# A change to a kernel

A Trainium2 kernel in raw Bass. Each change is traced through the code before it is run; then its result is given, and at the end why.

## The inputs

From the reference program:

~~~python
kernel_name = 'mk_adaln_d2_jaxref_r4_6a6db6'
~~~

The reference program's inputs, by name, type and shape:

~~~text
L0_attn_x: float32 [4, 1024, 256]
L0_attn_Wk: float32 [4, 128, 256]
L0_attn_Wq: float32 [4, 128, 256]
L0_attn_Wv: float32 [4, 128, 256]
L0_attn_W_out: float32 [256, 512]
L0_attn_b_out: float32 [256]
L0_ffn_weight: float32 [256, 256]
L0_ffn_bias: float32 [256]
L0_c: float32 [4, 256]
L0_wmod: float32 [256, 1536]
L1_attn_in_proj_w: float32 [256, 1024]
L1_attn_conv_w: float32 [512, 1, 4]
L1_attn_conv_b: float32 [512]
L1_attn_x_proj_w: float32 [512, 33]
L1_attn_dt_proj_w: float32 [1, 512]
L1_attn_dt_proj_b: float32 [512]
L1_attn_A_log: float32 [512, 16]
L1_attn_D_param: float32 [512]
L1_attn_c_proj_w: float32 [512, 256]
L1_ffn_wf: float32 [256, 256]
L1_ffn_uf: float32 [256, 256]
L1_ffn_bf: float32 [256]
L1_ffn_wi: float32 [256, 256]
L1_ffn_ui: float32 [256, 256]
L1_ffn_bi: float32 [256]
L1_ffn_wc: float32 [256, 256]
L1_ffn_uc: float32 [256, 256]
L1_ffn_bc: float32 [256]
L1_ffn_wo: float32 [256, 256]
L1_ffn_uo: float32 [256, 256]
L1_ffn_bo: float32 [256]
L1_ffn_in_c: float32 [256]
L1_c: float32 [4, 256]
L1_wmod: float32 [256, 1536]
~~~

## The kernel

This version passes the check below. Parts that the changes do not touch are left out, as marked.

~~~python
from contextlib import ExitStack, contextmanager
import concourse.bass as bass
from concourse import mybir
F32 = mybir.dt.float32
BF16 = mybir.dt.bfloat16
I32 = mybir.dt.int32
ALU = mybir.AluOpType
ACT = mybir.ActivationFunctionType
AX = mybir.AxisListType
P = 128
B, T, E = 4, 1024, 256
KE = E // P
J = T // P
HEADS = 4
DILATION = [1, 2, 4, 8]
DV = 128
NORM = DV ** -0.5
DI, NS = 512, 16
KD = DI // P
TAPS = 4
BLOCK = 32
HALF = 512
EPS = 1e-5
NEG = -1e30
ROWVECS = [(0, 2), (0, 3), (0, 4), (0, 5), (1, 2), (1, 5)]
GA0, SB0, CB0, GB0, GA1, GB1 = range(6)
COLVECS = [(0, 0, 1), (1, 0, 1), (1, 3, 4)]
PER_BATCH = {'pe': 222, 'act': 194, 'dve': 334, 'pool': 75, 'rows': 1, 'load': 2, 'rowload': 1, 'store': 2}
PER_SCAN = {"pe": 8, "act": 6, "dve": 8, "pool": 4}
class Mark:
    def __init__(self, line, const, batch, scan):
        self.line, self.const, self.batch, self.scan = line, const, batch, scan
    def before(self, n):
        return Mark(self.line, self.const - n, self.batch, self.scan)
class Line:
    def __init__(self, clock, name, sem, step=1):
        self.clock, self.name, self.sem, self.step = clock, name, sem, step
        self.count = 0
        clock.lines.append(self)
    def tick(self, ins):
        ins.then_inc(self.sem, self.step)
        self.count += 1
        return self.now()
    def now(self):
        return Mark(self, self.count, self.clock.batch, self.clock.scan)
class Clock:
    def __init__(self, nc):
        self.nc, self.lines, self.batch, self.scan = nc, [], None, None
        self.idle, self.seen = {}, {}
    def value(self, mark):
        v = mark.const
        if mark.batch is not None:
            v = mark.batch * PER_BATCH[mark.line.name] + v
        if mark.scan is not None:
            v = mark.scan * PER_SCAN[mark.line.name] + v
        return v * mark.line.step
    def wait(self, eng, *marks, alone=False):
        waited = False
        for m in marks:
            if m is None:
                continue
            key = (eng.engine, m.line.name, m.batch is not None, m.scan is not None)
            if self.seen.get(key, -1) >= m.const:
                continue
            self.seen[key] = m.const
            eng.wait_ge(m.line.sem, self.value(m))
            waited = True
            if eng is self.nc.sync:
                eng.sem_inc(self.idle[eng.engine], 1)
        if alone and waited and eng is not self.nc.sync:
            eng.sem_inc(self.idle[eng.engine], 1)
    def enter(self, kind, reg):
        if kind == "batch":
            self.batch = reg
        else:
            self.scan = reg
    @contextmanager
    def loop(self, kind, n):
        start = {line: line.count for line in self.lines}
        per = PER_BATCH if kind == "batch" else PER_SCAN
        self.seen = {}
        with self.nc.Fori(0, n) as i:
# ... lines 83 to 90 left out
def build(nc, d):
    with ExitStack() as ctx:
        def sb(name, shape, dt=F32):
            return ctx.enter_context(nc.sbuf_tensor(name, shape, dt))
        def semaphore(name):
            return ctx.enter_context(nc.semaphore(name))
        clock = Clock(nc)
        wait, ds = clock.wait, bass.ds
        pe, act, dve, pool, sp = nc.tensor, nc.scalar, nc.vector, nc.gpsimd, nc.sync
        PE, AC, DV_, PO = (Line(clock, n, semaphore("done_" + n)) for n in ("pe", "act", "dve", "pool"))
        for eng, n in ((pe, "pe"), (act, "act"), (dve, "dve"), (pool, "pool"), (sp, "sp")):
            clock.idle[eng.engine] = semaphore("idle_" + n)
        def dma_line(name):
            return Line(clock, name, semaphore("dma_" + name), 16)
        ps = ctx.enter_context(nc.psum_tensor("ps", [P, 8, HALF], F32))
        def load(name, shape, src, line, queue=sp, dt=F32):
            t = sb(name, shape, dt)
            return t, line.tick(queue.dma_start(t[:], src))
# ... lines 109 to 118 left out
        GATES = ["f", "i", "c", "o"]
# ... lines 120 to 122 left out
        VEC = {"conv": 0, "convb": 16, "dtb": 20, "D": 24, "bf": 28, "bi": 30, "bc": 32, "c0": 34, "dtw": 36, "dtx": 40}
# ... lines 124 to 135 left out
        gbias = sb("gbias", [P, E])
        xres = sb("xres", [P, J, E])
        cT = sb("cT", [P, KE, T])
        norm = {c: (sb("stats" + c, [P, J, 6]), sb("mv" + c, [P, J, 2]), sb("veps" + c, [P, J]), sb("rstd" + c, [P, J]))
# ... lines 140 to 147 left out
        def carve(n):
            o = used[0]
            used[0] += n
            assert used[0] <= arena.shape[1], used[0]
            return arena[:, o:o + n]
        def rows_view(a):
            return a.rearrange("p (j e) -> p j e", e=E)
# ... lines 155 to 168 left out
        R = [ring[:, 2 * i * T:2 * (i + 1) * T] for i in range(5)]
# ... lines 170 to 181 left out
        mod_d = nc.dram_tensor("mod_scratch", (B, 6, E), F32).ap()
        px_d = nc.dram_tensor("px_scratch", (B, T, E), F32).ap()
        xr_d = nc.dram_tensor("xr_scratch", (B, T, E), F32).ap()
        m = {}
        wm = arena[:, 0:2 * KE * 6 * E].rearrange("p (l k c) -> p l k c", l=2, k=KE)
        cTin = sb("cTin", [P, 2, KE, B])
        w0.tick(sp.dma_start(cTin[:], d["cT"]))
        w0.tick(sp.dma_start(wm, d["wmod"]))
        wn = arena[:, 8192:8192 + 2 * E].rearrange("p (j e) -> p j e", e=E)
        w0.tick(sp.dma_start(wn, d["ffn_w"]))
        w0.tick(sp.dma_start(vecs[:, 0:44], d["vecs"]))
        w0.tick(sp.dma_start(negA[:], d["A_log"]))
        m["first"] = w0.now()
        for t, n in ((wqT, "wqT"), (wkT, "wkT"), (wvT, "wvT"), (woT, "woT")):
            w1.tick(act.dma_start(t[:], d[n]))
# ... lines 197 to 200 left out
        for g in GATES:
            w1.tick(act.dma_start(gw[g][:], d["w" + g]))
            w1.tick(act.dma_start(gu[g][:], d["u" + g]))
        m["weights"] = w1.now()
        z = PO.tick(pool.memset(identF[:], 0.0))
        z2 = PO.tick(pool.memset(pick[:], 0.0))
        PO.tick(pool.memset(neghalf[:], -0.5))
        wait(pool, z)
        idm = PO.tick(pool.affine_select(out=identF[:], in_=identF[:], compare_op=ALU.not_equal, fill=1.0, base=0,
                                         pattern=[[-1, P]], channel_multiplier=1))
        wait(pool, z2)
        for part in range(3):
            zp = PO.tick(pool.affine_select(out=pick[:, 0:2 * NS, :], in_=pick[:, 0:2 * NS, :], compare_op=ALU.not_equal, fill=1.0,
                                            base=-32 * part, pattern=[[-1, 2 * NS], [0, P]], channel_multiplier=1))
            wait(pool, zp)
        cp = None
        for h, dil in enumerate(DILATION):
            L = J // dil
            wait(pool, cp)
            k = PO.tick(pool.memset(maskf[:], 0.0))
            mk = maskf[:].rearrange("p (b l) -> p b l", l=L)
            for pattern, base, mult in (([[-L, P // L], [-1, L]], 0, 1), ([[L, P // L], [0, L]], L - 1, -1),
                                        ([[-L, P // L], [0, L]], 0, 1)):
                wait(pool, k)
                k = PO.tick(pool.affine_select(out=mk, in_=mk, compare_op=ALU.is_ge, fill=NEG, base=base,
                                               pattern=pattern, channel_multiplier=mult))
            wait(dve, k)
            cp = DV_.tick(dve.tensor_copy(masks[:, h, :], maskf[:]))
        wait(dve, idm)
        DV_.tick(dve.tensor_copy(identB[:], identF[:]))
        m["consts"] = (DV_.now(), PO.now())
        wait(act, m["first"])
        sc_ = AC.tick(act.activation(cTin[:], cTin[:], ACT.Silu))
# ... lines 234 to 247 left out
                                      wm[:, l, k, idx * E + kk * P:idx * E + (kk + 1) * P], cTin[:, l, k, :],
                                      start=(k == 0), stop=(k == KE - 1))
        pc = PE.tick(x)
        wait(dve, pr)
        r = DV_.tick(dve.tensor_copy(modr, ps[0:B, 0:3, :].rearrange("b n (v e) -> b (n v) e", e=E)))
        msgn = arena[0:B, 22000:22000 + 6 * E].rearrange("b (v e) -> b v e", e=E)
        wait(dve, r)
        s = DV_.tick(dve.tensor_scalar(msgn, modr, 0.0, 2.0, ALU.is_ge, ALU.mult))
        wait(dve, s)
        s = DV_.tick(dve.tensor_scalar(msgn, msgn, -1.0, None, ALU.add))
        wait(dve, s)
        s = DV_.tick(dve.tensor_scalar(modr[:, CB0, :], modr[:, CB0, :], 1.0, None, ALU.add))
        for v in (GA0, GB0, GA1, GB1):
            s = DV_.tick(dve.tensor_tensor(modr[:, v, :], modr[:, v, :], msgn[:, v, :], ALU.mult))
        wait(dve, s)
        for v in (GA0, GB0, GA1, GB1):
            s = DV_.tick(dve.scalar_tensor_tensor(modr[:, v, :], modr[:, v, :], 0.25, msgn[:, v, :], ALU.max, ALU.mult))
        wait(sp, s)
        md = st = dma_line("store")
        md.tick(sp.dma_start(mod_d, modr))
        wait(dve, pc)
        s = DV_.tick(dve.tensor_copy(modT[:].rearrange("p c b -> p (c b)"), ps[:, 3, 0:12 * B]))
        wait(dve, s)
        for v in range(3):
            s = DV_.tick(dve.tensor_scalar(modT[:, v * 4 + 2:v * 4 + 4, :], modT[:, v * 4 + 2:v * 4 + 4, :], 1.0, None, ALU.add))
        ea = AC.tick(act.activation(negA[:], negA[:], ACT.Exp))
        wait(dve, ea)
        DV_.tick(dve.tensor_scalar(negA[:], negA[:], -1.0, None, ALU.mult))
        wait(dve, m["first"])
        for k in range(KE):
            DV_.tick(dve.tensor_copy(cT[:, k, :], vecs[:, VEC["c0"] + k:VEC["c0"] + k + 1].broadcast_to([P, T])))
        for k in range(KD):
            DV_.tick(dve.tensor_copy(dtcol[:, k, :], vecs[:, VEC["dtx"] + k:VEC["dtx"] + k + 1].broadcast_to([P, P])))
        def quantise(src, out, nblk, scr, after, result):
            wait(dve, *after)
            a = DV_.tick(dve.tensor_reduce(amax[:, 0:nblk], src, AX.X, ALU.max, apply_absolute_value=True))
            wait(dve, a)
            a = DV_.tick(dve.tensor_scalar(qsc[:, 0:nblk], amax[:, 0:nblk], 1.0 / 7.5, 1e-30, ALU.mult, ALU.max))
            wait(dve, a)
            a = DV_.tick(dve.reciprocal(qinv[:, 0:nblk], qsc[:, 0:nblk]))
            yield
            sc_b = qsc[:, 0:nblk].unsqueeze(2).broadcast_to([P, nblk, BLOCK])
            inv_b = qinv[:, 0:nblk].unsqueeze(2).broadcast_to([P, nblk, BLOCK])
            wait(dve, a)
            a = DV_.tick(dve.tensor_tensor(src, src, inv_b, ALU.mult))
            yield
            wait(dve, a)
            a = DV_.tick(dve.tensor_scalar(scr.bitcast(I32), src.bitcast(I32), 0x7F800000, None, ALU.bitwise_and))
            wait(dve, a)
            a = DV_.tick(dve.tensor_scalar(scr, scr, 1.0, 1.5 * 2 ** 20, ALU.max, ALU.mult))
            yield
            wait(dve, a)
            a = DV_.tick(dve.tensor_tensor(out, src, scr, ALU.add))
            yield
            wait(dve, a)
            a = DV_.tick(dve.tensor_tensor(out, out, scr, ALU.subtract))
            yield
            wait(dve, a)
            result["done"] = DV_.tick(dve.tensor_tensor(out, out, sc_b, ALU.mult))
        def row_stats(chain, src, after):
            stats, mv, veps, rstd = norm[chain]
            wait(dve, *after)
            for j in range(J):
                a = DV_.tick(dve.bn_stats(stats[:, j, :], src[:, j, :]))
            wait(dve, a, alone=True)
            for j in range(J):
                a = DV_.tick(dve.bn_aggr(mv[:, j, :], stats[:, j, :]))
            wait(dve, a)
            a = DV_.tick(dve.tensor_scalar(veps[:], mv[:, :, 1], EPS, None, ALU.add))
            wait(pool, a, alone=True)
            return PO.tick(pool.tensor_tensor(rstd[:], veps[:], neghalf[:], ALU.pow))
        def ln_columns(chain, src, hn, dst, banks, layer, col, after, done):
            r = row_stats(chain, src, after)
            _, mv, _, rstd = norm[chain]
            yield
            wait(dve, r)
            marks = []
            for j in range(J):
                marks.append(DV_.tick(dve.tensor_scalar(hn[:, j, :], src[:, j, :], mv[:, j, 0:1], rstd[:, j:j + 1],
                                                        ALU.subtract, ALU.mult)))
            yield
            freed = [None] * len(banks)
            n = 0
            for jh in range(2):
                wait(pe, marks[4 * jh + 3], *after)
                for k in range(KE):
                    q = banks[n % len(banks)]
                    wait(pe, freed[n % len(banks)])
                    for jj in range(4):
                        x = pe.transpose(ps[:, q, jj * P:(jj + 1) * P], hn[:, jh * 4 + jj, k * P:(k + 1) * P], identF[:])
                    x = PE.tick(x)
                    wait(act, x)
                    out = dst[:, k, :].rearrange("e (p j) -> e j p", j=J)[:, jh * 4:(jh + 1) * 4, :]
                    mod_ = modTb[layer]
                    a = AC.tick(act.activation(out, ps[:, q, :].rearrange("e (j p) -> e j p", j=4), ACT.Identity,
                                               bias=mod_[:, col + k:col + k + 1], scale=mod_[:, col + 2 + k:col + 3 + k]))
                    freed[n % len(banks)] = a
                    n += 1
                    yield
            done["ln" + chain] = a
        def add_branch(gate, res, tmp, q, bank, mark, after):
            wait(dve, mark, *after)
            two = slice(2 * q, 2 * q + 2)
            a = DV_.tick(dve.tensor_tensor(tmp[:, two, :], ps[:, bank, :].rearrange("p (j e) -> p j e", j=2),
                                           gate.broadcast_to([P, 2, E]), ALU.mult))
            wait(dve, a)
            return a, DV_.tick(dve.tensor_tensor(res[:, two, :], res[:, two, :], tmp[:, two, :], ALU.add))
        def bias_to_residual(gate, which, res, after):
            wait(pool, *after, alone=True)
            a = PO.tick(pool.tensor_tensor(gbias[:], rowmod[:, gate, :], bias_rows[:, which, :], ALU.mult))
            wait(pool, a, alone=True)
            return PO.tick(pool.tensor_tensor(res, res, gbias[:].unsqueeze(1).broadcast_to([P, J, E]), ALU.add))
        def everything():
            return PE.now(), AC.now(), DV_.now(), PO.now()
        wqd = arena[:, 9000:9000 + 2 * E]
        wscr = arena[:, 10000:10000 + 2 * E]
        v32 = lambda a: a.rearrange("p (n b) -> p n b", b=BLOCK)
        qd = {}
        for _ in quantise(v32(arena[:, 8192:8192 + 2 * E]), v32(wqd), 2 * E // BLOCK, v32(wscr), (m["first"],), qd):
            pass
        wait(pe, qd["done"])
        for k in range(KE):
            for jo in range(2):
                x = pe.transpose(ps[:, 4, (k * 2 + jo) * P:(k * 2 + jo + 1) * P],
                                 wqd[:, jo * E + k * P:jo * E + (k + 1) * P], identF[:])
        x = PE.tick(x)
        wait(dve, x)
        DV_.tick(dve.tensor_copy(ffnT[:].rearrange("p k e -> p (k e)"), ps[:, 4, :]))
        for eng in (pe, act, dve, pool, sp):
            wait(eng, m["weights"], md.now(), PE.now(), AC.now(), DV_.now(), PO.now())
        lx, ld, lr = dma_line("rows"), dma_line("load"), dma_line("rowload")
        done = {}
        def load_rows(b, free):
            wait(sp, *free)
            lx.tick(sp.dma_start(xin, d["x"][ds(b, 1), :, :].rearrange("o (j p) e -> p (o j) e", p=P)))
        def chain_b(b, xfree):
            one = ds(b, 1)
            xloaded = lx.now()
            wait(sp, *xfree)
            ld.tick(sp.dma_start(xrow, d["x"][one, :, :].rearrange("o (p j) e -> p (o j) e", j=J)))
            ld.tick(sp.dma_start(rowmod[:], mod_d[one, 0:4, :].broadcast_to([P, 4, E])))
            loaded = ld.now()
            wait(dve, *xfree, alone=True)
            mt = DV_.tick(dve.tensor_copy(modTb[0][:], modT[:, 0:4, one].rearrange("p c o -> p (c o)")))
            wait(act, mt)
            yield
            yield from ln_columns("B", xin, hnB, hB, (0, 1, 2, 3), 0, 0, (xloaded, *xfree), done)
            bias0 = bias_to_residual(GA0, 0, xrow, (loaded,))
            q_ev = k_ev = e_ev = v_ev = att_ev = None
            wait(pe, done["lnB"])
            bankpair = lambda q, n: (ps[:, q, 0:n] if n <= HALF else ps[:, q:q + 2, :].rearrange("p a c -> p (a c)"))
            for h, dil in enumerate(DILATION):
                L = J // dil
                n = P * L
                src = [hB[:, k, 0:T:dil] for k in range(KE)]
                for w, bank, prev in ((wqT, 0, e_ev), (wkT, 2, att_ev)):
                    wait(pe, prev)
                    for c in range(0, n, HALF):
                        w_ = min(HALF, n)
                        for k in range(KE):
                            x = pe.matmul(ps[:, bank + c // HALF, 0:w_], w[:, h, k, :], src[k][:, c:c + w_],
                                          start=(k == 0), stop=(k == KE - 1))
                    if bank == 0:
                        qm = PE.tick(x)
                    else:
                        km = PE.tick(x)
                wait(act, qm)
                q_ev = AC.tick(act.activation(qT[:, 0:n], bankpair(0, n), ACT.Copy))
                wait(dve, km)
                k_ev = DV_.tick(dve.tensor_copy(kT[:, 0:n], bankpair(2, n)))
                yield
                wait(pe, v_ev)
                for g in range(L):
                    for k in range(KE):
                        x = pe.matmul(ps[:, 4 + g // 4, (g % 4) * P:(g % 4 + 1) * P], src[k][:, g * P:(g + 1) * P],
                                      wvT[:, h, k, :], start=(k == 0), stop=(k == KE - 1))
                vm = PE.tick(x)
                yield
                wait(pe, q_ev, k_ev)
                for g in range(L):
                    o = ps[:, g // 4, (g % 4) * P:(g % 4 + 1) * P]
                    pe.matmul(o, kT[:, g * P:(g + 1) * P], qT[:, g * P:(g + 1) * P], start=True, stop=False)
                    x = pe.matmul(o, identB[:], masks[:, h, :], start=False, stop=True)
                sm = PE.tick(x)
                wait(dve, sm)
                a = DV_.tick(dve.tensor_reduce(smax[:, 0:L], bankpair(0, n).rearrange("p (g m) -> p g m", m=P), AX.X, ALU.max))
                wait(dve, a)
                a = DV_.tick(dve.tensor_scalar(smax[:, 0:L], smax[:, 0:L], -NORM, None, ALU.mult))
                wait(act, a)
                for g in range(L):
                    e_ev = AC.tick(act.activation(prob[:, g * P:(g + 1) * P], ps[:, g // 4, (g % 4) * P:(g % 4 + 1) * P],
                                                  ACT.Exp, bias=smax[:, g:g + 1], scale=NORM, accum_out=ssum[:, g:g + 1]))
                yield
                yield
                wait(dve, e_ev)
                a = DV_.tick(dve.reciprocal(ssum[:, 0:L], ssum[:, 0:L]))
                wait(dve, a, vm)
                v_ev = DV_.tick(dve.tensor_tensor(vs[:, 0:L, :], bankpair(4, n).rearrange("p (g v) -> p g v", v=P),
                                                  ssum[:, 0:L].unsqueeze(2).broadcast_to([P, L, P]), ALU.mult))
                yield
                wait(pe, v_ev, e_ev)
                for g in range(L):
                    x = pe.matmul(ps[:, 2 + g // 4, (g % 4) * P:(g % 4 + 1) * P], vs[:, g, :],
                                  prob[:, g * P:(g + 1) * P], start=True, stop=True)
                am = PE.tick(x)
                wait(act, am)
                att_ev = AC.tick(act.activation(att[h], bankpair(2, n), ACT.Copy))
                yield
            wait(pe, att_ev, v_ev)
            for q in range(4):
                for j in (2 * q, 2 * q + 1):
                    hs = [h for h in range(HEADS) if j % DILATION[h] == 0]
                    for h in hs:
                        L = J // DILATION[h]
                        x = pe.matmul(ps[:, q, (j % 2) * E:(j % 2 + 1) * E],
                                      att[h][:, j // DILATION[h]:P * L:L], woT[:, h, :],
                                      start=(h == hs[0]), stop=(h == hs[-1]))
                x = PE.tick(x)
                _, res = add_branch(rowmod[:, GA0:GA0 + 1, :], xrow, tmpB, q, q, x, (bias0, q_ev, k_ev))
                yield
            r = row_stats("B", xrow, (res,))
            _, mv, _, rstd = norm["B"]
            yield
            wait(dve, r)
            for j in range(J):
                a = DV_.tick(dve.scalar_tensor_tensor(hnB[:, j, :], xrow[:, j, :], mv[:, j, 0:1], rowmod[:, CB0, :],
                                                      ALU.subtract, ALU.mult))
            yield
            for j in range(J):
                wait(dve, a)
                a2 = DV_.tick(dve.scalar_tensor_tensor(hnB[:, j, :], hnB[:, j, :], rstd[:, j:j + 1], rowmod[:, SB0, :],
                                                       ALU.mult, ALU.add))
            bias0 = bias_to_residual(GB0, 1, xrow, (r, a))
            yield
            xd_flat = sz_flat[:, 0:2 * T]
            q_ = {}
            for _ in quantise(v32(R[2]), v32(xd_flat), J * E // BLOCK, v32(R[4]), (a2,), q_):
                yield
            xd = rows_view(xd_flat)
            wait(pe, q_["done"])
            for k in range(KE):
                for jh in range(2):
                    bank = 2 + k * 2 + jh
                    for jj in range(4):
                        x = pe.transpose(ps[:, bank, jj * P:(jj + 1) * P], xd[:, jh * 4 + jj, k * P:(k + 1) * P], identF[:])
                    x = PE.tick(x)
                    wait(act, x)
                    xt = AC.tick(act.activation(hB[:, k, jh * HALF:(jh + 1) * HALF], ps[:, bank, :], ACT.Copy))
                    yield
            wait(pe, xt)
            for q in range(4):
                for j in (2 * q, 2 * q + 1):
                    for k in range(KE):
                        x = pe.matmul(ps[:, q, (j % 2) * E:(j % 2 + 1) * E], hB[:, k, j * P:(j + 1) * P],
                                      ffnT[:, k, :], start=(k == 0), stop=(k == KE - 1))
                x = PE.tick(x)
                _, res = add_branch(rowmod[:, GB0:GB0 + 1, :], xrow, tmpB, q, q, x, (bias0,))
                yield
            one = ds(b, 1)
            wait(sp, done.get("resA"))
            lr.tick(sp.dma_start(rowmod1[:], mod_d[one, 4:5, :].broadcast_to([P, 1, E])))
            wait(dve, done.get("lnA"), alone=True)
            mt = DV_.tick(dve.tensor_copy(modTb[1][:], modT[:, 4:12, one].rearrange("p c o -> p (c o)")))
            wait(act, mt)
            yield from ln_columns("B", xrow, hnB, hB, (0, 1, 2, 3), 1, 0, (res,), done)
            wait(act, res, done.get("storedA"), done.get("lnA"))
            AC.tick(act.activation(xres[:], xrow, ACT.Copy))
        def mamba(b):
            first = everything()
            wait(dve, *first, st.now())
            pad = DV_.tick(dve.memset(xb_pad[:, :, 0:TAPS - 1], 0.0))
            wait(pe, *first)
            wait(act, *first, st.now())
            ev = [None] * 8
            for kd in range(KD):
                for c in range(2):
                    i = kd * 2 + c
                    bank = 4 + i % 4
# ... lines 526 to 546 left out
            def z_rows(g):
                bank = g % 4
                wait(pe, zev[g - 4] if g >= 4 else None)
                for k in range(KE):
                    x = pe.matmul(ps[:, bank, :], hB[:, k, g * P:(g + 1) * P], inw[:, k, DI:2 * DI],
                                  start=(k == 0), stop=(k == KE - 1))
                x = PE.tick(x)
                wait(act, x)
                zev.append(AC.tick(act.activation(sz[:, g, :], ps[:, bank, :], ACT.Silu)))
# ... lines 556 to 560 left out
            for g in range(4, 8):
                z_rows(g)
            z_done = PE.now()
            wait(pe, xcd, ev[7])
            for kd in range(KD):
# ... lines 566 to 609 left out
            def dt_and_u(kd):
                wait(dve, ln[kd // 2], rl, xcd)
                a = DV_.tick(dve.tensor_tensor(dt[:, kd, :], dt[:, kd, :], tb[:, kd, :], ALU.add))
                wait(dve, a)
                return a, DV_.tick(dve.tensor_tensor(u[:, kd, :], dt[:, kd, :], xc[:, kd, :], ALU.mult))
# ... lines 615 to 617 left out
            def broadcast_row(bank, row):
                one = pick[:, row, :] if isinstance(row, int) else pick[:, ds(row, 1), :].rearrange("p o m -> p (o m)")
                for c in range(2):
                    x = pe.matmul(ps[:, bank + c, :], one, bc3[0:96, c * HALF:(c + 1) * HALF], start=True, stop=True)
                return x
            def add_transposed(r, first):
                for g in range(J):
                    x = pe.matmul(yps[:, r, g * P:(g + 1) * P], gbuf[:, r, g * P:(g + 1) * P], identF[:],
                                  start=first and g % 4 == 0, stop=False, is_transpose=True, skip_group_check=True)
                return x
            def gate(pair):
                marks = []
                wait(dve, y_last, zev[-1])
                for r in range(2):
                    kd = 2 * pair + r
                    marks.append(DV_.tick(dve.tensor_tensor(y2[pair][:, :, r * P:(r + 1) * P],
                                                            yps[:, r, :].rearrange("p (g d) -> p g d", d=P),
                                                            sz[:, :, kd * P:(kd + 1) * P], ALU.mult)))
                return marks
            for pair in range(KD // 2):
                tiles = [2 * pair, 2 * pair + 1]
                if pair == 0:
# ... lines 640 to 643 left out
                    wait(pool, z_done, xcd, alone=True)
                    dx = [PO.tick(pool.tensor_scalar(gbuf[:, r, :], xc[:, tiles[r], :], vecs[:, VEC["D"] + tiles[r]:
                                                     VEC["D"] + tiles[r] + 1], None, ALU.mult)) for r in range(2)]
                    y_read = [zev[-1]] * 2
                    dt0, in0 = dt_and_u(0)
                    c_free = bcd
                else:
                    wait(pe, copied)
                    b0 = PE.tick(broadcast_row(6, 0))
                    wait(act, b0, PO.now())
                    bs = AC.tick(act.activation(bsb[:, 0, :], bps, ACT.Copy))
                    dt0, in0, c_free = DV_.now(), DV_.now(), DV_.now()
                wait(pe, bs)
                PE.tick(broadcast_row(6, 1))
                wait(act, dt0)
                ex = AC.tick(act.activation(abuf[:, 0, :], dt[:, tiles[0], :], ACT.Exp, scale=negA[:, tiles[0], 0:1]))
                wait(pool, bs, in0, alone=True)
                bx = PO.tick(pool.tensor_tensor(even[:, 0, :], u[:, tiles[0], :], bsb[:, 0, :], ALU.mult))
                if pair == 0:
                    dt_and_u(1)
# ... lines 664 to 681 left out
                def scan_pass(it, final):
                    (row_b, y0, row_c, y1), (copy_b, _, _), (gone1, scan1, gone0, scan0, prod1), (in1, _) = (
                        [line.now().before(k) for k in range(n - 1, -1, -1)]
                        for line, n in ((PE, 4), (AC, 3), (DV_, 5), (PO, 2)))
                    cols_ = lambda k, s: negA[:, k, s:s + 1] if isinstance(s, int) else negA[:, k, ds(s, 1)]
                    def scan(q, s, row, last, gone):
                        h = hbuf[row[1]][:, q, :]
                        wait(act, last, alone=True)
                        decay = AC.tick(act.activation(abuf[:, q, :], dt[:, tiles[q], :], ACT.Exp, scale=cols_(tiles[q], s)))
                        wait(pool, row[0], gone, alone=True)
                        inp = PO.tick(pool.tensor_tensor(h, u[:, tiles[q], :], bsb[:, row[1], :], ALU.mult))
                        wait(dve, decay, inp)
                        return inp, DV_.tick(dve.tensor_tensor_scan(h, abuf[:, q, :], h, 0.0, ALU.mult, ALU.add))
                    def product(q, parity, states, y):
                        wait(dve, states, row_c, y)
                        return DV_.tick(dve.tensor_tensor(gbuf[:, q, :], hbuf[parity][:, q, :], cps, ALU.mult))
# ... lines 698 to 719 left out
                        y1 = PE.tick(add_transposed(1, False))
                with clock.loop("scan", NS // 2 - 1) as it:
                    scan_pass(it, False)
                scan_pass(NS // 2 - 1, True)
                y_last, copied = PE.now(), AC.now()
            gate(1)
        def chain_a(b):
            wait(pe, *everything())
            wait(act, *everything())
            wait(dve, *everything())
            n = 0
            freed = [None, None]
            for kd in range(KD):
                for c in range(2):
                    bank = 6 + n % 2
                    wait(pe, freed[n % 2])
                    for g in range(4):
                        x = pe.transpose(ps[:, bank, g * P:(g + 1) * P],
                                         y2[kd // 2][:, 4 * c + g, (kd % 2) * P:(kd % 2 + 1) * P], identF[:])
                    x = PE.tick(x)
                    wait(act, x)
                    yt = freed[n % 2] = AC.tick(act.activation(y2T[:, kd, c * HALF:(c + 1) * HALF], ps[:, bank, :], ACT.Copy))
                    n += 1
                    yield
            wait(pe, yt)
            wait(dve, lr.now())
            for q in range(4):
                bank = 6 + q % 2
                wait(pe, freed[q % 2])
                for j in (2 * q, 2 * q + 1):
                    for kd in range(KD):
                        x = pe.matmul(ps[:, bank, (j % 2) * E:(j % 2 + 1) * E], y2T[:, kd, j:T:J], cpw[:, kd, :],
                                      start=(kd == 0), stop=(kd == KD - 1))
                    if j % 2 == 0:
                        yield
                x = PE.tick(x)
                freed[q % 2], res = add_branch(rowmod1[:], xres, tmpA, q, bank, x, (yt,))
                yield
            wait(sp, res)
            done["resA"] = res
            done["storedA"] = st.tick(sp.dma_start(xr_d[ds(b, 1), :, :].rearrange("o (p j) e -> p (o j) e", j=J), xres[:]))
            wait(pe, *freed)
            yield from ln_columns("A", xres, hnA, hA, (6, 7), 1, 4, (res,), done)
            wait(pe, done["lnA"])
            ev = []
            n = 0
            for g in "fic":
                for mt_ in range(KE):
                    for c in range(2):
                        bank = 6 + n % 2
                        wait(pe, ev[n - 2] if n >= 2 else None)
                        for w, src in ((gw[g], hA), (gu[g], cT)):
                            for k in range(KE):
                                x = pe.matmul(ps[:, bank, :], w[:, k, mt_ * P:(mt_ + 1) * P], src[:, k, c * HALF:(c + 1) * HALF],
                                              start=(w is gw[g] and k == 0), stop=(w is gu[g] and k == KE - 1))
                            if w is gw[g]:
                                yield
                        x = PE.tick(x)
                        wait(act, x)
                        bcol = VEC["b" + g] + mt_
                        ev.append(AC.tick(act.activation(gates[g][:, mt_, c * HALF:(c + 1) * HALF], ps[:, bank, :],
                                                         ACT.Tanh if g == "c" else ACT.Sigmoid, bias=vecs[:, bcol:bcol + 1])))
                        n += 1
                        yield
            last_use = PE.now()
            freed = [ev[-2], ev[-1]]
            for q in range(4):
                bank = 6 + q % 2
                wait(pe, freed[q % 2])
                for j in (2 * q, 2 * q + 1):
                    for k in range(KE):
                        x = pe.matmul(ps[:, bank, (j % 2) * E:(j % 2 + 1) * E], hA[:, k, j:T:J], gw["o"][:, k, :],
                                      start=(k == 0), stop=(k == KE - 1))
                x = PE.tick(x)
                wait(dve, x)
                freed[q % 2] = px = DV_.tick(dve.tensor_tensor(
                    pxA[:, 2 * q:2 * q + 2, :], ps[:, bank, :].rearrange("p (j e) -> p j e", j=2),
                    bias_rows[:, 2:3, :].broadcast_to([P, 2, E]), ALU.add))
                if q == 0:
                    wait(dve, ev[-1], last_use)
                    a = DV_.tick(dve.tensor_tensor(cT[:], cT[:], gates["f"], ALU.mult))
                    wait(pool, ev[-1])
                    a2 = PO.tick(pool.tensor_tensor(gates["i"], gates["i"], gates["c"], ALU.mult))
                yield
            wait(dve, a, a2)
            DV_.tick(dve.tensor_tensor(cT[:], cT[:], gates["i"], ALU.add))
            wait(sp, px)
            st.tick(sp.dma_start(px_d[ds(b, 1), :, :].rearrange("o (p j) e -> p (o j) e", j=J), pxA))
        def beside(other, main):
            due = 0.0
            for w in main:
                due += 0.7 if w is None else w
                while due >= 1:
                    due -= 1
                    next(other, None)
            for _ in other:
                pass
        load_rows(0, everything())
        beside(iter(()), chain_b(0, everything()))
        with clock.loop("batch", B - 1) as b:
            done.clear()
            load_rows(b + 1, everything())
            mamba(b)
            beside(chain_a(b), chain_b(b + 1, (*everything(), st.now())))
        mamba(B - 1)
        for _ in chain_a(B - 1):
            pass
        wait(pe, DV_.now(), AC.now())
        om = []
        for j in range(J):
            for k in range(KE):
                x = pe.matmul(ps[:, j // 2, (j % 2) * E:(j % 2 + 1) * E], cT[:, k, j:T:J], gu["o"][:, k, :],
                              start=(k == 0), stop=(k == KE - 1))
            if j % 2:
                om.append(PE.tick(x))
        fin = [dma_line(f"fin{i}") for i in range(B)]
        out_line = dma_line("out")
        stored = st.now()
        cu = ps[:, 0:4, :].rearrange("p q (j e) -> p (q j) e", j=2)
        wait(sp, stored, PE.now(), AC.now(), DV_.now(), PO.now())
        area = [arena[:, 4608 * i:4608 * (i + 1)] for i in range(B)]
        for i in range(B):
            pxb, xrb = rows_view(area[i][:, 0:2048]), rows_view(area[i][:, 2048:4096])
            fin[i].tick(sp.dma_start(pxb, px_d[i].rearrange("(p j) e -> p j e", j=J)))
            fin[i].tick(sp.dma_start(xrb, xr_d[i].rearrange("(p j) e -> p j e", j=J)))
            fin[i].tick(sp.dma_start(area[i][:, 4096:4096 + E], mod_d[i:i + 1, GB1, :].broadcast_to([P, E])))
        for i in range(B):
            pxb, xrb = rows_view(area[i][:, 0:2048]), rows_view(area[i][:, 2048:4096])
            g = area[i][:, 4096:4096 + E].unsqueeze(1).broadcast_to([P, J, E])
            wait(dve, fin[i].now(), *om)
            a = DV_.tick(dve.tensor_tensor(pxb, pxb, cu, ALU.add))
            wait(act, a)
            a = AC.tick(act.activation(pxb, pxb, ACT.Tanh))
            wait(pool, a, fin[i].now())
            a = PO.tick(pool.tensor_tensor(pxb, pxb, g, ALU.mult))
            wait(dve, a)
            a = DV_.tick(dve.tensor_tensor(xrb, xrb, pxb, ALU.add))
            wait(sp, a)
            out_line.tick(sp.dma_start(d["out"][i].rearrange("(p j) e -> p j e", j=J), xrb))
        wait(sp, out_line.now(), stored)
def layout(inputs):
    import numpy as np
    a = {k: np.asarray(v) for k, v in inputs.items()}
    def cols(w):
        return w.reshape(-1, P, w.shape[-1]).transpose(1, 0, 2)
    def per_head(w):
        return w.transpose(0, 2, 1).reshape(HEADS, KE, P, DV).transpose(2, 0, 1, 3)
    def vec(v):
        return v.reshape(-1, P).T
    conv = a["L1_attn_conv_w"].reshape(KD, P, TAPS).transpose(1, 0, 2).reshape(P, KD * TAPS)
    out = {
        "x": a["L0_attn_x"],
        "cT": np.stack([cols(a["L0_c"].T), cols(a["L1_c"].T)], axis=1),
        "wmod": np.stack([cols(a["L0_wmod"]), cols(a["L1_wmod"])], axis=1),
        "ffn_w": cols(a["L0_ffn_weight"]),
        "vecs": np.concatenate([conv, vec(a["L1_attn_conv_b"]), vec(a["L1_attn_dt_proj_b"]), vec(a["L1_attn_D_param"]),
                                vec(a["L1_ffn_bf"]), vec(a["L1_ffn_bi"]), vec(a["L1_ffn_bc"]), vec(a["L1_ffn_in_c"]),
                                vec(a["L1_attn_dt_proj_w"][0]), vec(a["L1_attn_x_proj_w"][:, 2 * NS])], axis=1),
        "A_log": cols(a["L1_attn_A_log"]),
        "wqT": per_head(a["L0_attn_Wq"]), "wkT": per_head(a["L0_attn_Wk"]), "wvT": per_head(a["L0_attn_Wv"]),
        "woT": cols(a["L0_attn_W_out"].T),
        "bias_rows": np.stack([a["L0_attn_b_out"], a["L0_ffn_bias"], a["L1_ffn_bo"]]),
        "inw": cols(a["L1_attn_in_proj_w"]), "xpw": cols(a["L1_attn_x_proj_w"][:, :2 * NS]),
        "cpw": cols(a["L1_attn_c_proj_w"]),
    }
    for g in "fico":
        out["w" + g] = cols(a["L1_ffn_w" + g].T)
        out["u" + g] = cols(a["L1_ffn_u" + g].T)
    return {k: np.ascontiguousarray(v) for k, v in out.items()}
def kernel(**inputs):
    import numpy as np
    import concourse.bacc as bacc
    from concourse.bass_utils import run_bass_kernel_spmd
    nc = bacc.Bacc("TRN2", target_bir_lowering=False, num_devices=1)
    arrays, d = {}, {}
    for name, a in layout(inputs).items():
        arrays["in_" + name] = a
        d[name] = nc.dram_tensor("in_" + name, a.shape, F32, kind="ExternalInput").ap()
    d["out"] = nc.dram_tensor("out_x", (B, T, E), F32, kind="ExternalOutput").ap()
    build(nc, d)
# ... lines 900 to 902 left out
~~~

## The check

Each version is built for the chip and then run in the instruction-level simulator with its race detector on. The run must end, and the outputs must be finite and agree with the reference within bounds. A version can fail by a data race, a semaphore race, a deadlock, NaN or inf, wrong values, a read of memory that it has not written, or a refusal by the build. The simulator fills memory that was never written with NaN and refuses most reads of bytes that still belong to an earlier tile.

## Change 1, to the kernel above

~~~diff
--- before.py
+++ after.py
@@ -285,23 +285,23 @@
             a = DV_.tick(dve.tensor_scalar(qsc[:, 0:nblk], amax[:, 0:nblk], 1.0 / 7.5, 1e-30, ALU.mult, ALU.max))
             wait(dve, a)
             a = DV_.tick(dve.reciprocal(qinv[:, 0:nblk], qsc[:, 0:nblk]))
-            yield
+            yield 1.5
             sc_b = qsc[:, 0:nblk].unsqueeze(2).broadcast_to([P, nblk, BLOCK])
             inv_b = qinv[:, 0:nblk].unsqueeze(2).broadcast_to([P, nblk, BLOCK])
             wait(dve, a)
             a = DV_.tick(dve.tensor_tensor(src, src, inv_b, ALU.mult))
-            yield
+            yield 1.5
             wait(dve, a)
             a = DV_.tick(dve.tensor_scalar(scr.bitcast(I32), src.bitcast(I32), 0x7F800000, None, ALU.bitwise_and))
             wait(dve, a)
             a = DV_.tick(dve.tensor_scalar(scr, scr, 1.0, 1.5 * 2 ** 20, ALU.max, ALU.mult))
-            yield
+            yield 1.5
             wait(dve, a)
             a = DV_.tick(dve.tensor_tensor(out, src, scr, ALU.add))
-            yield
+            yield 1.5
             wait(dve, a)
             a = DV_.tick(dve.tensor_tensor(out, out, scr, ALU.subtract))
-            yield
+            yield 1.5
             wait(dve, a)
             result["done"] = DV_.tick(dve.tensor_tensor(out, out, sc_b, ALU.mult))
         def row_stats(chain, src, after):
@@ -319,13 +319,13 @@
         def ln_columns(chain, src, hn, dst, banks, layer, col, after, done):
             r = row_stats(chain, src, after)
             _, mv, _, rstd = norm[chain]
-            yield
+            yield 2.5
             wait(dve, r)
             marks = []
             for j in range(J):
                 marks.append(DV_.tick(dve.tensor_scalar(hn[:, j, :], src[:, j, :], mv[:, j, 0:1], rstd[:, j:j + 1],
                                                         ALU.subtract, ALU.mult)))
-            yield
+            yield 1.5
             freed = [None] * len(banks)
             n = 0
             for jh in range(2):
@@ -415,14 +415,14 @@
                 q_ev = AC.tick(act.activation(qT[:, 0:n], bankpair(0, n), ACT.Copy))
                 wait(dve, km)
                 k_ev = DV_.tick(dve.tensor_copy(kT[:, 0:n], bankpair(2, n)))
-                yield
+                yield 0.3
                 wait(pe, v_ev)
                 for g in range(L):
                     for k in range(KE):
                         x = pe.matmul(ps[:, 4 + g // 4, (g % 4) * P:(g % 4 + 1) * P], src[k][:, g * P:(g + 1) * P],
                                       wvT[:, h, k, :], start=(k == 0), stop=(k == KE - 1))
                 vm = PE.tick(x)
-                yield
+                yield 0.3
                 wait(pe, q_ev, k_ev)
                 for g in range(L):
                     o = ps[:, g // 4, (g % 4) * P:(g % 4 + 1) * P]
@@ -437,14 +437,14 @@
                 for g in range(L):
                     e_ev = AC.tick(act.activation(prob[:, g * P:(g + 1) * P], ps[:, g // 4, (g % 4) * P:(g % 4 + 1) * P],
                                                   ACT.Exp, bias=smax[:, g:g + 1], scale=NORM, accum_out=ssum[:, g:g + 1]))
-                yield
-                yield
+                yield 1
+                yield 1
                 wait(dve, e_ev)
                 a = DV_.tick(dve.reciprocal(ssum[:, 0:L], ssum[:, 0:L]))
                 wait(dve, a, vm)
                 v_ev = DV_.tick(dve.tensor_tensor(vs[:, 0:L, :], bankpair(4, n).rearrange("p (g v) -> p g v", v=P),
                                                   ssum[:, 0:L].unsqueeze(2).broadcast_to([P, L, P]), ALU.mult))
-                yield
+                yield 0.6
                 wait(pe, v_ev, e_ev)
                 for g in range(L):
                     x = pe.matmul(ps[:, 2 + g // 4, (g % 4) * P:(g % 4 + 1) * P], vs[:, g, :],
@@ -452,7 +452,7 @@
                 am = PE.tick(x)
                 wait(act, am)
                 att_ev = AC.tick(act.activation(att[h], bankpair(2, n), ACT.Copy))
-                yield
+                yield 0.3
             wait(pe, att_ev, v_ev)
             for q in range(4):
                 for j in (2 * q, 2 * q + 1):
@@ -467,22 +467,23 @@
                 yield
             r = row_stats("B", xrow, (res,))
             _, mv, _, rstd = norm["B"]
-            yield
+            yield 2.5
             wait(dve, r)
             for j in range(J):
                 a = DV_.tick(dve.scalar_tensor_tensor(hnB[:, j, :], xrow[:, j, :], mv[:, j, 0:1], rowmod[:, CB0, :],
                                                       ALU.subtract, ALU.mult))
-            yield
+            yield 1.5
             for j in range(J):
                 wait(dve, a)
                 a2 = DV_.tick(dve.scalar_tensor_tensor(hnB[:, j, :], hnB[:, j, :], rstd[:, j:j + 1], rowmod[:, SB0, :],
                                                        ALU.mult, ALU.add))
             bias0 = bias_to_residual(GB0, 1, xrow, (r, a))
-            yield
+            yield 1.5
             xd_flat = sz_flat[:, 0:2 * T]
             q_ = {}
             for _ in quantise(v32(R[2]), v32(xd_flat), J * E // BLOCK, v32(R[4]), (a2,), q_):
-                yield
+                yield 1.5
+            yield 1
             xd = rows_view(xd_flat)
             wait(pe, q_["done"])
             for k in range(KE):
~~~

### Trace

1. The hunks in order.
 - `quantise`: its five bare `yield`s become `yield 1.5` (amax, qsc, qinv, src, scr, out; DVE only).
 - `ln_columns`: the two yields after `row_stats` and after the `hn` loop become 2.5 and 1.5.
 - Head loop of `chain_b`: six yields become 0.3, 0.3, 1, 1, 0.6, 0.3 (banks 0-5).
 - Tail of `chain_b`: 2.5, 1.5, 1.5, then 1.5 for each quantise step, and one new `yield 1` before `wait(pe, q_["done"])`.
 - No instruction, shape, operand or tick is added. Only the interleave made by `beside` moves, through `due += 0.7 if w is None else w`.

2. Do the counts of ticks still match `PER_BATCH`? Both generators are drained completely (`for _ in other: pass`) and no tick is added, so 222/194/334/75 per batch and the DMA counts 1, 2, 1, 2 stay. The new `yield 1` emits nothing. In the call before the loop, `other` is empty, so weights have no effect. Initialisation code uses `quantise` with `pass`, also without effect.

3. Positions in `chain_a`, by number of `next` calls.
 - Transposes: calls 1-8, one per (kd, c).
 - Projection: 4 q times 2 yields, calls 9-16. `wait(dve, lr.now())` is emitted in call 9.
 - Call 17 sets `done["resA"]`, issues the xr store with `done["storedA"] = st.tick(...)`, and runs `row_stats`. Call 18 is the `hn` loop, calls 19-22 the four transposes.
 - Call 23 sets `done["lnA"]` and starts the gates. There are 12 gate tiles with 2 yields each, yields 23-46. The last gate activation `ev[-1]` is emitted in call 46.
 - The output gate q = 0..3 ends at yields 47-50. Call 51 emits the cT add, `wait(sp, px)` and the px store on `st`.

4. Positions in `chain_b`, before the change: 1 + 6 + 24 + 4 + 3 + 5 + 4 + 4 = 51 yields before `wait(sp, done.get("resA"))`, 35.7 units, 35 calls. Six more in the last `ln_columns` give 39.9, so 39 calls before the final ACT copy to `xres`.

5. After the change: first yield 0.7; `ln_columns` 2.5 + 1.5 + 2.8 = 6.8, sum 7.5. Heads: 4 x 3.5 = 14, sum 21.5. Output projection 2.8, sum 24.3. Then 2.5 + 1.5 + 1.5 gives 29.8, quantise 5 x 1.5 gives 37.3, the new yield 38.3, transposes 41.1, ffn 43.9. So 43 calls precede the `lr` load. The last `ln_columns` adds 6.8, sum 50.7, so 50 calls precede the final copy.

6. Can `done.get("resA")`, `"lnA"` or `"storedA"` now be None? They are set in calls 17, 23 and 17. At the lr load 43 calls have run, so all exist. `rowmod1` is overwritten after resA, and `modTb[1]` after lnA. The `lr.now()` of `chain_a` is taken in call 9, long before the new lr tick. Each of these is closed by its own explicit mark.

7. PSUM: chain A uses banks 6 and 7 only. Chain B uses 0-3, 4-5 for V, and `bank = 2 + k * 2 + jh`, 2-5. No bank is shared, so a shift of pace makes no collision. Within B the reuse is by explicit marks: `wait(pe, prev)`, `v_ev`, `q_["done"]`, `xt`. Head loop buffers: `prob` is rewritten after `wait(act, am)`; `vs` after `e_ev`, which follows that wait in ACT's queue; `kT` after `km`. None relies on chain A.

8. Deadlock: every wait names a mark already emitted, and each queue is in emission order, so the emission order itself is a valid execution. The `seen` table skips a wait only where that engine already waited for at least that count. No cycle arises.

9. Arena aliases between chains (`sz_flat`, `ring`, `y2T`, `gates`, `pxA`) depend on carve lines that are left out. They cannot be settled here.

10. The store semaphore. Each batch puts two DMAs on the one line `st`: xr (call 17) and px (call 51), both on the SP queue, 16 increments each. `chain_b` ends with `wait(act, res, done.get("storedA"), done.get("lnA"))`, a wait for the first of the two only. Is the px store ordered behind that wait? The Trainium skill's DMA page states that completions are not FIFO and that with two DMAs in flight on one semaphore, the later one's early increments can fill the earlier one's count.

11. Order before the change: 39 calls precede the ACT wait, so gate activations up to `ev[-1]` (call 46) lie behind it in ACT's strict FIFO. The output matmuls do `wait(pe, freed[q % 2])` with `freed = [ev[-2], ev[-1]]`, then DVE `px`, then `wait(sp, px)`. The px store therefore cannot start until ACT has passed the storedA wait. It was ordered through the gates.

12. Order after the change: by call 50 all gate activations and all four `px` ops are emitted ahead of the ACT wait. The px store in call 51 waits only on `px`, a DVE mark from call 50. That DVE op depends on PE matmuls and on earlier `ev`/`px` marks, none behind the ACT copy. SP carries no wait for storedA either, and neither PE nor DVE waits for it. So px's 16 increments are unordered with ACT's wait for storedA.

13. Could ACT's wait be skipped by `seen`? In `mamba`, `wait(act, *first, st.now())` records the count before this batch's xr store, one lower than storedA. The wait is really emitted. With xr partly landed, the px increments can bring the sum to the waited value, and ACT would overwrite `xres` under the running store. The finale uses separate `fin{i}` lines for exactly such partial waits.

14. Weighing: tick counts, `done` marks and PSUM hold. The riskiest shift is that chain A now runs nearly to its end before chain B's last copy, and this removes the indirect order between the storedA wait and the px store. The fault is in the happens-before graph of every loop trip. Unseen arena aliases could give a data race instead, but the printed lines point to the semaphore. The forecast is a semaphore race on `dma_store`.

Verdict before the run: it fails with a semaphore race (chance of passing: 17 in 100).

### Result

The version failed with a semaphore race.

~~~text
SemaphoreRace: SP (I-3592) increments semaphore 111:dma_store from 32 to 48 and is not ordered after Activation (I-3578)'s wait for it >= 32, which can be met by SP (I-2900) (incremented it to 32) and also by this update: on hardware the wait may pass after either.
~~~

## Trying a fix

Steps 10 to 13 found it: I-2900 is likely the xr store, I-3592 the px store, and I-3578 ACT's `storedA` wait. The repair can put px's increments behind xr's. A `storedA` wait on SP does so and keeps the new pace.

~~~diff
--- before.py
+++ after.py
@@ -805,5 +805,5 @@
             wait(dve, a, a2)
             DV_.tick(dve.tensor_tensor(cT[:], cT[:], gates["i"], ALU.add))
-            wait(sp, px)
+            wait(sp, px, done["storedA"])
             st.tick(sp.dma_start(px_d[ds(b, 1), :, :].rearrange("o (p j) e -> p (o j) e", j=J), pxA))
         def beside(other, main):
~~~

SP now issues px only after all 16 increments of xr have landed, so no px increment can help to meet ACT's wait for 32. `seen` should not skip the new wait: SP's earlier `st.now()` in `chain_b` is one store lower. No tick on a counted line is added, and the xr store waits on nothing later, so no deadlock. The remaining risk is a data race through left-out arena aliases, hidden by the first error. Chance of passing: 88 in 100.

The patched version passed the check.

The pass confirms that holding the px store back until the xr store has landed removes the race, with nothing further reported; the patched version was not run on a chip. The patch cures the fault and keeps every new weight. It gives up the overlap of the two scratch stores and holds SP's queue until the xr store has landed. The remark on arena aliases rests on left-out lines.

## Why change 1 failed

An increment that a wait did not count is safe when it is ordered after the wait, or after the increments that the wait counted; the message faults one that is ordered after neither. Before the change the later gate activations stood behind ACT's `storedA` wait in its FIFO, and the output matmuls, `px` and the px store depended on them.

A run on a chip could give wrong results. The Trainium skill's DMA page says that two DMAs in flight on one semaphore can fill each other's count, so `xres` could be overwritten while still being read. That needs some engines to finish the px store while another has not finished the xr store, although many instructions lie between the two; how often it would happen was not measured, and no version was run on a chip.

The trace in hindsight. The forecast was right. Step 12 decided it, resting on the counts of steps 3 to 5, which recount correctly. Steps 10 and 13 name the wait and the store that the message reports. Step 9 left the arena aliases open because of left-out lines; the patched version keeps the same pacing and passes, so the checker finds no race there, which settles nothing about the chip.

To carry over. When a change only re-paces two interleaved emission streams, recount where each wait on a shared DMA semaphore lands, and check that every later DMA on that semaphore is still ordered after the wait or after the increments that it counts.
